# A change to a kernel

A Trainium2 kernel in raw Bass. Each change is traced through the code before it is run; then its result is given, and at the end why.

## The inputs

The reference program's inputs, by name, type and shape:

~~~text
x: float32 [8, 128, 512]
ctx_4096: float32 [8, 128, 512]
mask_BxSxS2_bk0: bool [8, 128, 128]
L0_attn_Wq: float32 [512, 512]
L0_attn_Wk: float32 [128, 512]
L0_attn_Wv: float32 [128, 512]
L0_attn_Wo: float32 [512, 512]
L0_xattn_position_bias: float32 [32, 128, 128]
L0_xattn_ln_weight: float32 [512]
L0_xattn_w_q: float32 [4096, 512]
L0_xattn_w_k: float32 [4096, 512]
L0_xattn_w_v: float32 [4096, 512]
L0_xattn_w_out: float32 [512, 4096]
L0_ffn_W_base: float32 [512, 512]
L0_ffn_b_base: float32 [512]
L0_ffn_lora_A: float32 [16, 8, 512]
L0_ffn_lora_B: float32 [16, 512, 8]
L0_ffn_router_W: float32 [16, 512]
L0_ffn_router_b: float32 [16]
L0_ffn_domain_prior: float32 [16]
L0_ffn_active: int32 [4]
~~~

## The kernel

This version passes the check below. Parts that the changes do not touch are left out, as marked.

~~~python
from contextlib import ExitStack
import numpy as np
import concourse.bass as bass
from concourse import mybir
ALU = mybir.AluOpType
ACT = mybir.ActivationFunctionType
AX_X = mybir.AxisListType.X
F32 = mybir.dt.float32
F32R = mybir.dt.float32r
I32 = mybir.dt.int32
U8 = mybir.dt.uint8
P = 128
B, T, D = 8, 128, 512
KC = D // P
H1, G1, DH1 = 32, 8, 16
R1 = H1 // G1
KV1 = G1 * DH1
STK = 4 * DH1
H2, DH2 = 32, 128
HG = 2
NG = H2 // HG
HALF = B // 2
TILES = 2 * HG
E, RK, EA = 16, 8, 4
LN_EPS = 1e-5
PRIOR_EPS = 1e-12
SCALING = 2.0
MASKED = -1.0e30
FLOOR = -1.0e29
PARTS = ((0, 0), (0, 1), (1, 0))
NE = E * RK + E
EXPERT_INPUTS = ("wbase", "war", "wB", "b_base")
def gate(nc, spare):
    nc.vector.memset(spare, 0.0)
class Chain:
    def __init__(self, eng, sem, start):
        self.eng, self.sem, self.start, self.n = eng, sem, start, 0
    def link(self, ins):
        self.n += 1
        ins.then_inc(self.sem, 1)
        self.eng.wait_ge(self.sem, self.start + self.n)
def build(nc, a):
    out_d = a["out"].rearrange("b t d -> (b t) d")
    with ExitStack() as whole:
        def sb(ctx, name, shape, dt=F32):
            return ctx.enter_context(nc.sbuf_tensor(name, shape, dt))
        def sem(name):
            return whole.enter_context(nc.semaphore(name))
        banks = [whole.enter_context(nc.psum_tensor(f"bank{i}", [P, 512], F32)) for i in range(8)]
        xnT = [sb(whole, f"xnT_{s}", [P, KC, B * T], F32R) for s in ("hi", "lo")]
        acc = sb(whole, "acc", [P, B, D])
        stage = sb(whole, "stage", [P, KC * B * T])
        ident = sb(whole, "ident", [P, P])
        spare = sb(whole, "spare", [P, 4])
        s_stage = self_attention(nc, a, whole, sb, sem, banks, xnT, acc, stage, ident, spare)
        cross_attention(nc, a, whole, sb, sem, banks, xnT, acc, stage, s_stage, ident, spare, out_d)
def f32(ap):
    return ap.bitcast(F32)
def at_least(eng, sem, value):
    if not isinstance(value, int) or value > 0:
        eng.wait_ge(sem, value)
def live(b):
    return not isinstance(b, int) or 0 <= b < B
def steps(eng, step):
    step(0, 0)
    step(1, 1)
    with eng.Fori(1, B // 2) as pair:
        step(2 * pair, 0)
        step(2 * pair + 1, 1)
    step(B, 0)
    step(B + 1, 1)
def self_attention(nc, a, whole, sb, sem, banks, xnT, acc, stage, ident, spare):
    with ExitStack() as ctx:
        NW = D + 2 * KV1 + D
# ... lines 75 to 86 left out
        q3 = sb(ctx, "q3", [P, H1, STK])
        k3 = sb(ctx, "k3", [P, G1, 2, STK])
        q3T = sb(ctx, "q3T", [P, 2, H1 // 2, T], F32R)
        k3T = sb(ctx, "k3T", [P, 2, G1, 2 * T], F32R)
        v1 = sb(ctx, "v1", [P, 2, G1, DH1 + 1])
        sm = sb(ctx, "sm1", [P, 2, R1, T])
        pr = sb(ctx, "pr1", [P, 2, R1, T])
        prT = sb(ctx, "prT1", [P, 2, R1, T])
        mx = sb(ctx, "mx1", [P, 2, R1])
        rs = sb(ctx, "rs1", [P, H1])
        on = sb(ctx, "on", [P, H1, DH1])
# ... lines 98 to 103 left out
        cols = sb(ctx, "cols1", [P, 4])
        QB, KVB, TA, SA, SB_, PT, O0, O1 = banks
        tb = [TA, QB]
        s_bank = [SA, SB_]
        o_bank = [O0, O1]
        HB = H1 // 2
        s_const, s_w, s_x, s_res = sem("a_const_in"), [sem(f"a_weights_in{i}") for i in range(2)], sem("a_xT_in"), sem("a_x_in")
# ... lines 111 to 114 left out
        s_rq, s_rk, s_rot, s_v1 = sem("a_q_turned"), sem("a_k_turned"), sem("a_rotated"), sem("a_v1")
# ... lines 116 to 118 left out
        s_pt, s_ptc, s_pv = sem("a_probs_transposed"), sem("a_prT"), sem("a_pv")
        s_rs, s_on, s_onT = sem("a_recip_sums"), sem("a_on"), sem("a_on_transposed")
        s_onhi, s_onlo, s_wout = sem("a_onT_hi"), sem("a_onT_lo"), sem("a_wout")
        s_y, s_bn, s_mv, s_r, s_x1, s_acc = (sem("a_" + n) for n in ("y", "bn", "mean_var", "inverse_roots", "x1", "acc"))
        s_xn, s_xnT, s_xnhi, s_xnlo = sem("a_xn"), sem("a_xn_transposed"), sem("a_xnT_hi"), sem("a_xnT_lo")
        c_pool = sem("a_pool_chain")
        block = ctx.enter_context(nc.Block())
        def tile(t, j, back):
            b = t - 1 if j >= back else t - 2
            return b, (j - back) % G1, b * G1 + (j - back) % G1
        @block.sync
        def _(sp):
            for c in range(KC):
                if c >= 2:
                    sp.wait_ge(s_wlo, c - 1)
                sp.dma_start(w_raw[c % 2][:], a["w1"][c]).then_inc(s_w[c % 2], 16)
                if c == 0:
                    sp.dma_start(xT_raw[:], a["xT"][0]).then_inc(s_x, 16)
                if c == 1:
                    sp.dma_start(ident[:], a["ident"]).then_inc(s_const, 16)
                    sp.dma_start(rope[:], a["rope"]).then_inc(s_const, 16)
                    sp.dma_start(causal[:], a["causal"]).then_inc(s_const, 16)
                    sp.dma_start(lnw[:], a["lnw"].partition_broadcast(P)).then_inc(s_const, 16)
            with sp.Fori(1, B) as b:
                sp.wait_ge(s_xlo, b)
                sp.dma_start(xT_raw[:], a["xT"][bass.ds(b, 1)].rearrange("b p c t -> p (b c) t")).then_inc(s_x, 16)
        @block.gpsimd
        def _(pool):
            nc.gpsimd.memset(minus_half[:], -0.5)
            nc.gpsimd.memset(eps[:], LN_EPS)
            nc.gpsimd.memset(v1[:], 1.0)
            nc.gpsimd.memset(q3[:], 0.0)
            nc.gpsimd.memset(k3[:], 0.0)
            nc.gpsimd.memset(f32(k3T[:]), 0.0).then_inc(s_fill, 1)
            pool.wait_ge(s_fill, 1)
            nc.gpsimd.dma_start(acc[:], a["x"]).then_inc(s_res, 16)
            nc.gpsimd.dma_start(stage[:], a["cT"]).then_inc(s_stage, 16)
            def step(t, par):
                for j in range(G1):
                    if live(t - 1):
                        n = (t - 1) * G1 + j
                        pool.wait_ge(s_mx, n + 1)
                        nc.gpsimd.tensor_tensor(sm[:, j % 2], sm[:, j % 2],
                                                mx[:, j % 2].rearrange("p (r one) -> p r one", one=1)
                                                .broadcast_to([P, R1, T]), ALU.subtract).then_inc(s_sub, 1)
                    if j == 0 and live(t):
                        pool.wait_ge(s_xhi, t + 1)
                        nc.gpsimd.tensor_tensor(xT[1][:], xT_raw[:], f32(xT[0][:]), ALU.subtract).then_inc(s_xlo, 1)
                    if j == 3 and live(t):
                        pool.wait_ge(s_rk, t + 1)
                        at_least(pool, s_k3lo, t)
                        nc.gpsimd.tensor_tensor(rot[:], rot_a[:], rot_b[:], ALU.add).then_inc(s_rot, 1)
                    if j == 4 and live(t - 2):
                        link = Chain(pool, c_pool, 4 * (t - 2))
                        pool.wait_ge(s_mv, t - 1)
                        link.link(nc.gpsimd.tensor_tensor(cols[:, 0:1], mv[:, 1:2], eps[:], ALU.add))
                        link.link(nc.gpsimd.tensor_tensor(cols[:, 0:1], cols[:, 0:1], minus_half[:], ALU.pow))
                        link.link(nc.gpsimd.tensor_tensor(cols[:, 1:2], cols[:, 0:1], cols[:, 0:1], ALU.mult))
                        nc.gpsimd.tensor_tensor(cols[:, 1:2], cols[:, 1:2], mv[:, 1:2], ALU.mult).then_inc(c_pool, 1)
                        assert link.n == 3
                        pool.wait_ge(c_pool, 4 * (t - 2) + 4)
                        nc.gpsimd.tensor_tensor(cols[:, 2:3], cols[:, 1:2], eps[:], ALU.add)\
                            .then_inc(s_r, 1)
                        pool.wait_ge(s_r, 2 * (t - 2) + 1)
                        nc.gpsimd.tensor_tensor(cols[:, 3:4], cols[:, 2:3], minus_half[:], ALU.pow).then_inc(s_r, 1)
                    if j == 5 and live(t):
                        pool.wait_ge(s_hi3, t + 1)
                        nc.gpsimd.tensor_tensor(q3[:, :, 2 * DH1:3 * DH1],
                                                rot[:, 0:D].rearrange("p (h d) -> p h d", d=DH1),
                                                q3[:, :, 0:DH1], ALU.subtract).then_inc(s_q3lo, 1)
                    if j == 5 and live(t - 2):
                        pool.wait_ge(s_x1, t - 1)
                        nc.gpsimd.tensor_tensor(acc[:, bass.ds(t - 2, 1), :].rearrange("p b d -> p (b d)"), x1[:],
                                                x1[:], ALU.add).then_inc(s_acc, 1)
            steps(pool, step)
        @block.scalar
        def _(act):
            for c in range(KC):
                act.wait_ge(s_w[c % 2], 16 * (c // 2) + 16)
                nc.scalar.copy(w[0][:, c], w_raw[c % 2][:]).then_inc(s_whi, 1)
            act.wait_ge(s_fill, 1)
            def step(t, par):
                for j in range(G1):
                    b, i, n = tile(t, j, 1)
                    if live(b):
                        act.wait_ge(s_sub, n + 1)
                        at_least(act, s_pt, n - 1)
                        nc.scalar.activation(pr[:, i % 2], sm[:, i % 2], ACT.Exp).then_inc(s_p, 1)
                    b, i, n = tile(t, j, 2)
                    if live(b):
                        act.wait_ge(s_pt, n + 1)
                        at_least(act, s_pv, n - 1)
                        nc.scalar.copy(prT[:, i % 2], PT[:].rearrange("p (r t) -> p r t", r=R1)).then_inc(s_ptc, 1)
                    if j == 0 and live(t):
                        act.wait_ge(s_x, 16 * t + 16)
                        at_least(act, s_kv, t)
                        nc.scalar.copy(xT[0][:], xT_raw[:]).then_inc(s_xhi, 1)
                    if j == 2 and live(t - 2):
                        act.wait_ge(s_onT, t - 1)
                        nc.scalar.copy(onT[0][:], TA[:].rearrange("p (c t) -> p c t", c=KC)).then_inc(s_onhi, 1)
                    if j == 4 and live(t):
                        act.wait_ge(s_rot, t + 1)
                        nc.scalar.copy(q3[:, :, 0:2 * DH1].bitcast(F32R).rearrange("p h (two d) -> p h two d", two=2),
                                       rot[:, 0:D].rearrange("p (h one d) -> p h one d", one=1, d=DH1)
                                       .broadcast_to([P, H1, 2, DH1]))
                        nc.scalar.copy(k3[:, :, 0, 0:DH1].bitcast(F32R),
                                       rot[:, D:D + KV1].rearrange("p (g d) -> p g d", d=DH1)).then_inc(s_hi3, 1)
                    if j == 6 and live(t - 2):
                        act.wait_ge(s_xnT, t - 1)
                        nc.scalar.copy(xnT[0][:, :, bass.ds((t - 2) * T, T)],
                                       KVB[:].rearrange("p (c t) -> p c t", c=KC)).then_inc(s_xnhi, 1)
                    if j >= 6 and live(t):
                        for m in (range(2) if j == 6 else range(2, 6)):
                            act.wait_ge(s_t3, 6 * t + m + 1)
                            src = tb[m % 2][:].rearrange("p (h t) -> p h t", h=4)
                            if m < 4:
                                nc.scalar.copy(q3T[:, par, 4 * m:4 * m + 4, :], src).then_inc(s_q3T, 1)
                                continue
                            g = slice(4 * (m - 4), 4 * (m - 4) + 4)
                            nc.scalar.copy(k3T[0:STK, par, g, 0:T], src[0:STK])
                            nc.scalar.copy(k3T[STK:P, par, g, T:2 * T], src[STK:P]).then_inc(s_k3T, 1)
            steps(act, step)
        @block.vector
        def _(dve):
            for c in range(KC):
                dve.wait_ge(s_whi, c + 1)
                nc.vector.tensor_tensor(w[1][:, c], w_raw[c % 2][:], f32(w[0][:, c]), ALU.subtract).then_inc(s_wlo, 1)
            dve.wait_ge(s_const, 64)
            dve.wait_ge(s_fill, 1)
            def turn(ps, lo, n, tab):
                half, nh = DH1 // 2, n // DH1
                src = ps[:, 0:n].rearrange("p (h d) -> p h d", d=DH1)
                ra = rot_a[:, lo:lo + n].rearrange("p (h d) -> p h d", d=DH1)
                rb = rot_b[:, lo:lo + n].rearrange("p (h d) -> p h d", d=DH1)
                def table(i, x, y):
                    return rope[:, tab + i:tab + i + 1, x:y].broadcast_to([P, nh, y - x])
                nc.vector.tensor_tensor(ra, src, table(0, 0, DH1), ALU.mult)
                nc.vector.tensor_tensor(rb[:, :, 0:half], src[:, :, half:DH1], table(1, 0, half), ALU.mult)
                return nc.vector.tensor_tensor(rb[:, :, half:DH1], src[:, :, 0:half], table(1, half, DH1), ALU.mult)
            def normalise(b, i):
                o = o_bank[i][:, 0:HB * (DH1 + 1)].rearrange("p (h d) -> p h d", d=DH1 + 1)
                hs = slice(i * HB, (i + 1) * HB)
                dve.wait_ge(s_pv, G1 * b + (i + 1) * G1 // 2)
                nc.vector.reciprocal(rs[:, hs], o[:, :, DH1]).then_inc(s_rs, 1)
                dve.wait_ge(s_rs, 2 * b + i + 1)
                nc.vector.tensor_tensor(on[:, hs, :], o[:, :, 0:DH1],
                                        rs[:, hs].rearrange("p (h one) -> p h one", one=1)
                                        .broadcast_to([P, HB, DH1]), ALU.mult).then_inc(s_on, 1)
            def step(t, par):
                for j in range(G1):
                    if live(t - 1):
                        n = (t - 1) * G1 + j
                        dve.wait_ge(s_s, n + 1)
                        at_least(dve, s_p, n - 1)
                        gate(nc, spare[:, j % 2:j % 2 + 1])
                        for r in range(R1):
                            ins = nc.vector.tensor_tensor_reduce(
                                sm[:, j % 2, r], s_bank[j % 2][:, r * T:(r + 1) * T], causal[:], 1.0, MASKED,
                                ALU.add, ALU.max, mx[:, j % 2, r:r + 1])
                        ins.then_inc(s_mx, 1)
                    if j == 1 and live(t - 2):
                        normalise(t - 2, 1)
                    if j == 2 and live(t):
                        dve.wait_ge(s_q, t + 1)
                        turn(QB, 0, D, 0).then_inc(s_rq, 1)
                    if j == 3 and live(t - 2):
                        dve.wait_ge(s_onhi, t - 1)
                        nc.vector.tensor_tensor(onT[1][:], TA[:].rearrange("p (c t) -> p c t", c=KC), f32(onT[0][:]),
                                                ALU.subtract).then_inc(s_onlo, 1)
                    if j == 3 and live(t):
                        dve.wait_ge(s_kv, t + 1)
                        turn(KVB, D, KV1, 2).then_inc(s_rk, 1)
                        nc.vector.tensor_copy(v1[:, par, :, 0:DH1],
                                              KVB[:, KV1:2 * KV1].rearrange("p (g d) -> p g d", d=DH1))\
                            .then_inc(s_v1, 1)
                    if j == 4 and live(t - 2):
                        dve.wait_ge(s_wout, t - 1)
                        at_least(dve, s_res, 16)
                        nc.vector.tensor_tensor(y[:], QB[:], acc[:, bass.ds(t - 2, 1), :].rearrange("p b d -> p (b d)"),
                                                ALU.add).then_inc(s_y, 1)
                        dve.wait_ge(s_y, t - 1)
                        nc.vector.bn_stats(st[:], y[:]).then_inc(s_bn, 1)
                        dve.wait_ge(s_bn, t - 1)
                        gate(nc, spare[:, 2:3])
                        nc.vector.bn_aggr(mv[:], st[:]).then_inc(s_mv, 1)
                    if j == 5 and live(t):
                        dve.wait_ge(s_hi3, t + 1)
                        nc.vector.tensor_copy(k3[:, :, 0, 2 * DH1:3 * DH1], k3[:, :, 0, 0:DH1])
                        nc.vector.tensor_tensor(k3[:, :, 0, DH1:2 * DH1],
                                                rot[:, D:D + KV1].rearrange("p (g d) -> p g d", d=DH1),
                                                k3[:, :, 0, 0:DH1], ALU.subtract).then_inc(s_k3a, 1)
                        dve.wait_ge(s_k3a, t + 1)
                        nc.vector.tensor_copy(k3[:, :, 1, 0:3 * DH1], k3[:, :, 0, 0:3 * DH1]).then_inc(s_k3lo, 1)
                    if j == 5 and live(t - 2):
                        dve.wait_ge(s_r, 2 * (t - 1))
                        nc.vector.tensor_scalar(x1[:], y[:], mv[:, 0:1], cols[:, 0:1], ALU.subtract, ALU.mult)\
                            .then_inc(s_x1, 1)
                        dve.wait_ge(s_x1, t - 1)
                        nc.vector.scalar_tensor_tensor(out=xn[:], in0=x1[:], scalar=cols[:, 3:4], in1=lnw[:],
                                                       op0=ALU.mult, op1=ALU.mult).then_inc(s_xn, 1)
                    if j == 6 and live(t - 1):
                        normalise(t - 1, 0)
                    if j == 7 and live(t - 2):
                        dve.wait_ge(s_xnhi, t - 1)
                        nc.vector.tensor_tensor(xnT[1][:, :, bass.ds((t - 2) * T, T)],
                                                KVB[:].rearrange("p (c t) -> p c t", c=KC),
                                                f32(xnT[0][:, :, bass.ds((t - 2) * T, T)]), ALU.subtract)\
                            .then_inc(s_xnlo, 1)
            steps(dve, step)
        @block.tensor
        def _(pe):
            pe.wait_ge(s_const, 64)
            pe.wait_ge(s_wlo, KC)
            def four(bank, blocks):
                for k, blk in enumerate(blocks):
                    ins = nc.tensor.transpose(bank[:, k * T:(k + 1) * T], blk, ident[:])
                return ins
            def x_times(bank, lo, n):
                return product(nc, bank[:, 0:n], [[(xT[p][:, c, :], w[q][:, c, lo:lo + n]) for c in range(KC)]
                                                  for p, q in PARTS])
            def stacks(t, m):
                if m == 0:
                    pe.wait_ge(s_q3lo, t + 1)
                    pe.wait_ge(s_k3lo, t + 1)
                    if live(t - 2):
                        pe.wait_ge(s_onlo, t - 1)
                if m == 1 and live(t - 2):
                    pe.wait_ge(s_y, t - 1)
                if m >= 2:
                    pe.wait_ge(s_q3T, 4 * t + m - 1)
                four(tb[m % 2], [q3[:, 8 * m + 2 * k:8 * m + 2 * k + 2, :].rearrange("p h s -> p (h s)") if m < 4 else
                                 k3[:, 4 * (m - 4) + k].rearrange("p two s -> p (two s)") for k in range(4)])\
                    .then_inc(s_t3, 1)
            def step(t, par):
                for j in range(G1):
                    if live(t - 1):
                        n = (t - 1) * G1 + j
                        if j == 0:
                            pe.wait_ge(s_q3T, 4 * t)
                            pe.wait_ge(s_k3T, 2 * t)
                        at_least(pe, s_mx, n - 1)
                        for k in range(2):
                            ins = nc.tensor.matmul(s_bank[j % 2][:, 2 * k * T:2 * (k + 1) * T],
                                                   q3T[:, 1 - par, 2 * j + k, :], k3T[:, 1 - par, j, :],
                                                   start=True, stop=True)
                        ins.then_inc(s_s, 1)
                    b, i, n = tile(t, j, 2)
                    if live(b):
                        pe.wait_ge(s_p, n + 1)
                        four(PT, [pr[:, i % 2, r] for r in range(R1)]).then_inc(s_pt, 1)
                    if j == 1 and live(t):
                        pe.wait_ge(s_xlo, t + 1)
                        x_times(QB, 0, D).then_inc(s_q, 1)
                    if j == 2 and live(t):
                        x_times(KVB, D, 2 * KV1).then_inc(s_kv, 1)
                    if j == 2 and live(t - 2):
                        pe.wait_ge(s_on, 2 * (t - 1))
                        four(TA, [on[:, 8 * c:8 * c + 8, :].rearrange("p h d -> p (h d)") for c in range(KC)])\
                            .then_inc(s_onT, 1)
                    if j == 3 and live(t - 2):
                        pe.wait_ge(s_onlo, t - 1)
                        if live(t):
                            pe.wait_ge(s_rq, t + 1)
                        product(nc, QB[:], [[(onT[p][:, c, :], w[q][:, c, NW - D:]) for c in range(KC)]
                                            for p, q in PARTS]).then_inc(s_wout, 1)
                    if j == 6 and live(t - 2):
                        pe.wait_ge(s_xn, t - 1)
                        if live(t):
                            pe.wait_ge(s_v1, t + 1)
                        four(KVB, [xn[:, c * P:(c + 1) * P] for c in range(KC)]).then_inc(s_xnT, 1)
                    if j == 6 and live(t):
                        for m in range(2):
                            stacks(t, m)
                    if j == 7 and live(t):
                        for m in range(2, 6):
                            stacks(t, m)
                    if live(b):
                        pe.wait_ge(s_ptc, n + 1)
                        if i in (0, G1 // 2):
                            at_least(pe, s_on, 2 * b - 1 + 2 * i // G1)
                            pe.wait_ge(s_v1, b + 1)
                        for r in range(R1):
                            h = R1 * i + r
                            col = (h % HB) * (DH1 + 1)
                            ins = nc.tensor.matmul(o_bank[h // HB][:, col:col + DH1 + 1], prT[:, i % 2, r],
                                                   v1[:, par if j < 2 else 1 - par, i, :],
                                                   start=True, stop=True)
                        ins.then_inc(s_pv, 1)
            steps(pe, step)
    return s_stage
def product(nc, out, parts, start=True):
    pairs = [p for part in parts for p in part]
    for i, (lhs, rhs) in enumerate(pairs):
        ins = nc.tensor.matmul(out, lhs, rhs, start=start and i == 0, stop=i == len(pairs) - 1)
    return ins
def cross_attention(nc, a, whole, sb, sem, banks, xnT, acc, stage, s_stage, ident, spare, out_d):
    with ExitStack() as ctx:
# ... lines 416 to 430 left out
        pr = sb(ctx, "pr", [P, 2, HALF, T])
        prT = sb(ctx, "prT", [P, HALF, T])
        mx = sb(ctx, "mx", [P, 2, HALF])
        nmx = sb(ctx, "nmx", [P, 2, HALF])
# ... lines 435 to 437 left out
        S = banks[0:2]
        PQ, PK, PT, PO = banks[2:6]
        PX = banks[6:8]
# ... lines 441 to 472 left out
        XT, AR, UT, BASE = [PQ, PK], S, PT, [PO, PX[0], PX[1]]
# ... lines 474 to 482 left out
        SOFT = 6
# ... lines 484 to 496 left out
        s_t, s_prT, s_pv = sem("b_probs_transposed"), sem("b_prT"), sem("b_pv")
# ... lines 498 to 500 left out
        DVE_CHAIN = 3
        block = ctx.enter_context(nc.Block())
        def one(ap, g):
            return ap[bass.ds(g, 1)]
        def groups(eng, step):
            step(0, True, False)
            with eng.Fori(1, NG - 1) as g:
                step(g, False, False)
            step(NG - 1, False, True)
        def old_out(g, s, first):
            if first:
                return None
            return (B * (g - 1), B * (g - 1) + HALF, B * (g - 1) + HALF, B * g)[s]
        @block.sync
        def _(sp):
            def load_qk(i, g):
                sp.dma_start(qk_raw[i][:], one(a["wqk"], g)[:, :, i].rearrange("g p q c j -> p (g q) c j"))\
                    .then_inc(s_qk_in[i], 16)
            def load_v(g):
                sp.dma_start(v_raw[:], one(a["wv"], g).rearrange("g p c j -> p (g c) j")).then_inc(s_v_in, 16)
            def load_o(g):
                sp.dma_start(o_raw[:], one(a["wo"], g).rearrange("g p i n -> p (g i) n")).then_inc(s_o_in, 16)
            def load_bias(g):
                sp.dma_start(bias[:], one(a["bias"], g).rearrange("g p i k -> p (g i) k")).then_inc(s_bias_in, 16)
            load_qk(0, 0)
            load_v(0)
            load_qk(1, 0)
            sp.dma_start(mask8[:], a["mask"]).then_inc(s_mask_in, 16)
            load_bias(0)
            load_o(0)
            for n0 in ("router_b", "prior", "iota"):
                sp.dma_start(small[n0][:], a[n0]).then_inc(e_small, 16)
            sp.dma_start(active[:], a["active"].partition_broadcast(P)).then_inc(e_act_in, 16)
            sp.wait_ge(s_clo, KC)
            at = 0
            for name in EXPERT_INPUTS:
                n = a[name].shape[1]
                sp.dma_start(stage[:, at:at + n], a[name]).then_inc(s_experts_in, 16)
                at += n
            with sp.Fori(0, NG - 1) as g:
                sp.wait_ge(s_wv, g + 1)
                load_v(g + 1)
                sp.wait_ge(s_wqk[0], g + 1)
                load_qk(0, g + 1)
                sp.wait_ge(s_wqk[1], g + 1)
                load_qk(1, g + 1)
                sp.wait_ge(s_wo, g + 1)
                load_o(g + 1)
                sp.wait_ge(s_bm, TILES * g + TILES)
                load_bias(g + 1)
            for b in range(B):
                sp.wait_ge(e_o, b + 1)
                sp.dma_start(out_d[b * T:(b + 1) * T, :], acc[:, b]).then_inc(e_st, 16)
            sp.wait_ge(e_st, 16 * B)
        @block.gpsimd
        def _(pool):
            def bias_mask(g, s, first):
                n = TILES * g + s
                if s == 0:
                    pool.wait_ge(s_bias_in, 16 * g + 16)
                if not first or s >= 2:
                    pool.wait_ge(s_nm, n - 1)
                nc.gpsimd.tensor_tensor(bm[:, s % 2], mask[:, HALF * (s // HG):HALF * (s // HG + 1), :],
                                        bias[:, s % HG:s % HG + 1, :].broadcast_to([P, HALF, T]), ALU.add)\
                    .then_inc(s_bm, 1)
            def rstd_x(p):
                pool.wait_ge(e_mvx, 2 * p + 2)
                nc.gpsimd.tensor_tensor(rstx[:, 2 * p:2 * p + 2], mvx[:, 2 * p:2 * p + 2, 1], eps[:], ALU.add)\
                    .then_inc(e_vex, 1)
                pool.wait_ge(e_vex, p + 1)
                nc.gpsimd.tensor_tensor(rstx[:, 2 * p:2 * p + 2], rstx[:, 2 * p:2 * p + 2], minus_half[:], ALU.pow)\
                    .then_inc(e_rx, 1)
            def add_bias(b):
                pool.wait_ge(e_x2, b + 1)
                nc.gpsimd.tensor_tensor(acc[:, b], x2[:, b % 2], b_base, ALU.add).then_inc(e_xb, 1)
            def rstd_y(b):
                pool.wait_ge(e_mvy, b + 1)
                nc.gpsimd.tensor_tensor(rsty[:, b:b + 1], mvy[:, b, 1:2], eps[:, 0:1], ALU.add).then_inc(e_vey, 1)
                pool.wait_ge(e_vey, b + 1)
                nc.gpsimd.tensor_tensor(rsty[:, b:b + 1], rsty[:, b:b + 1], minus_half[:, 0:1], ALU.pow)\
                    .then_inc(e_pwy, 1)
                pool.wait_ge(e_pwy, b + 1)
                nc.gpsimd.tensor_scalar(nmry[:, b:b + 1], mvy[:, b, 0:1], rsty[:, b:b + 1], -1.0, ALU.mult, ALU.mult)\
                    .then_inc(e_ry, 1)
            nc.gpsimd.memset(eps[:], LN_EPS)
            nc.gpsimd.memset(minus_half[:], -0.5).then_inc(e_half, 1)
            pool.wait_ge(e_half, 1)
            pool.wait_ge(s_mask, 1)
            for s in range(TILES):
                bias_mask(0, s, True)
            with pool.Fori(1, NG) as g:
                for s in range(TILES):
                    bias_mask(g, s, False)
            pool.wait_ge(s_experts_in, 16 * len(EXPERT_INPUTS))
            rstd_x(0)
            add_bias(0)
            add_bias(1)
            rstd_x(1)
            add_bias(2)
            add_bias(3)
            rstd_x(2)
            add_bias(4)
            add_bias(5)
            rstd_x(3)
            rstd_y(0)
            rstd_y(1)
            add_bias(6)
            add_bias(7)
            for b in range(2, B):
                rstd_y(b)
        @block.scalar
        def _(act):
            def hi_qk(i, g, first=False):
                act.wait_ge(s_qk_in[i], 16 * g + 16)
                if not first:
                    act.wait_ge(s_k, TILES * g - 1 + i)
                nc.scalar.copy(wqk[i][0][:], qk_raw[i][:]).then_inc(s_wqk_h[i], 1)
            def hi_v(g, first=False):
                act.wait_ge(s_v_in, 16 * g + 16)
                if not first:
                    act.wait_ge(s_v, B * g)
                nc.scalar.copy(wv[0][:], v_raw[:]).then_inc(s_wv_h, 1)
            def hi_o(g, first):
                act.wait_ge(s_o_in, 16 * g + 16)
                if not first:
                    act.wait_ge(s_out, B * g)
                nc.scalar.copy(wo[0][:], o_raw[:]).then_inc(s_wo_h, 1)
            def copy_qk(n, m):
                act.wait_ge(s_q, n + 1)
                nc.scalar.copy(qT[:, m % 2], PQ[:]).then_inc(s_qT, 1)
                act.wait_ge(s_k, n + 1)
                nc.scalar.copy(kT[:, m % 2], PK[:]).then_inc(s_kT, 1)
            def copy_v(c, b, used):
                act.wait_ge(s_v, c + 1)
                if used is not None:
                    act.wait_ge(s_pv, used)
                nc.scalar.copy(v[:, b, :], PX[b % 2][:, 0:HG * DH2]).then_inc(s_vc, 1)
            def exps(n, s, first):
                act.wait_ge(s_nm, n + 1)
                if not first or s >= 2:
                    act.wait_ge(s_t, n - 1)
                for k in range(HALF):
                    e = nc.scalar.activation(pr[:, s % 2, k], sm[:, s % 2, k], ACT.Exp,
                                             bias=nmx[:, s % 2, k:k + 1], accum_out=sums[:, s % 2, k:k + 1])
                e.then_inc(s_e, 1)
            def copy_prT(n, first):
                act.wait_ge(s_t, n + 1)
                if not first:
                    act.wait_ge(s_pv, n)
                nc.scalar.copy(prT[:], PT[:].rearrange("p (b t) -> p b t", b=HALF)).then_inc(s_prT, 1)
            def at_hi(n, s, used):
                act.wait_ge(s_pv, n + 1)
                if used is not None:
                    act.wait_ge(s_out, used)
                nc.scalar.copy(at[0][:, s // HG, s % HG], PO[:]).then_inc(s_ah, 1)
            def hi_x2(b):
                act.wait_ge(e_xt, b + 1)
                nc.scalar.copy(xnT[0][:, :, b * T:(b + 1) * T], XT[b % 2][:].rearrange("p (c t) -> p c t", c=KC))\
                    .then_inc(e_xh, 1)
            def exp_alpha(p):
                act.wait_ge(e_lg, p + 1)
                nc.scalar.activation(alpha[:], logit[:], ACT.Exp).then_inc(e_e, 1)
            def copy_uT(p):
                act.wait_ge(e_ut, p + 1)
                nc.scalar.copy(uT, UT[:, 0:2 * T]).then_inc(e_uc, 1)
            def last_norm(b):
                act.wait_ge(e_ry, b + 1)
                nc.scalar.activation(acc[:, b], y2[:, b % 2], ACT.Identity, bias=nmry[:, b:b + 1],
                                     scale=rsty[:, b:b + 1]).then_inc(e_o, 1)
            def step(g, first, last):
                for s in range(TILES):
                    n = TILES * g + s
                    if s == 2:
                        if not last:
                            hi_v(g + 1)
                        hi_o(g, first)
                        if not last:
                            hi_qk(0, g + 1)
                    if s == 3 and not last:
                        hi_qk(1, g + 1)
                    if s == 1 and last:
                        act.wait_ge(s_experts_in, 16 * len(EXPERT_INPUTS))
                        act.wait_ge(s_k, TILES * NG - 2)
                        for c in range(KC):
                            nc.scalar.copy(wb[0][:, c], wb_raw[:, c]).then_inc(e_wbh, 1)
                    if s == 3 and last:
                        act.wait_ge(s_k, TILES * NG)
                        act.wait_ge(s_v, B * NG)
                        nc.scalar.copy(war[0], war_raw).then_inc(e_warh, 1)
                    exps(n, s, first)
                    if not (last and s == TILES - 1):
                        copy_qk(n + 1, s + 1)
                    prev = not (first and s == 0)
                    if prev:
                        copy_prT(n - 1, first and s == 1)
                    b = (HALF + 2 * s) % B
                    has_v = not (last and s >= 2)
                    used = (None if first else TILES * g) if s < 2 else TILES * g + 2
                    if has_v:
                        copy_v(2 * n + HALF, b, used)
                    if prev:
                        at_hi(n - 1, (s - 1) % TILES, old_out(g, s, first))
                    if has_v:
                        copy_v(2 * n + HALF + 1, b + 1, used)
                if last:
                    n = TILES * NG
                    copy_prT(n - 1, False)
                    at_hi(n - 1, TILES - 1, B * (NG - 1))
                    for b in range(4):
                        hi_x2(b)
                    exp_alpha(0)
                    copy_uT(0)
                    hi_x2(4)
                    hi_x2(5)
                    exp_alpha(1)
                    copy_uT(1)
                    hi_x2(6)
                    hi_x2(7)
                    last_norm(0)
                    last_norm(1)
                    exp_alpha(2)
                    copy_uT(2)
                    last_norm(2)
                    last_norm(3)
                    exp_alpha(3)
                    copy_uT(3)
                    for b in range(4, B):
                        last_norm(b)
# ... lines 729 to 741 left out
        def _(dve):
            def lo(parts, raw, s_h, s_done, count):
                dve.wait_ge(s_h, count)
                nc.vector.tensor_tensor(parts[1][:], raw[:], f32(parts[0][:]), ALU.subtract).then_inc(s_done, 1)
            def masked_scores(n, s, first, link):
                dve.wait_ge(s_s, n + 1)
# ... lines 748 to 757 left out
            def normalise(n, s, link):
                dve.wait_ge(s_e, n + 1)
                link.link(nc.vector.tensor_scalar(rsum[:, s % 2], sums[:, s % 2], 0.5, None, ALU.max))
                link.link(nc.vector.reciprocal(rsum[:, s % 2], rsum[:, s % 2]))
                nc.vector.tensor_tensor(pr[:, s % 2], pr[:, s % 2],
                                        rsum[:, s % 2].rearrange("p (b one) -> p b one", one=1)
                                        .broadcast_to([P, HALF, T]), ALU.mult).then_inc(s_p, 1)
            def at_lo(n, s):
                dve.wait_ge(s_ah, n + 1)
                nc.vector.tensor_tensor(at[1][:, s // HG, s % HG], PO[:], f32(at[0][:, s // HG, s % HG]),
                                        ALU.subtract).then_inc(s_al, 1)
            def accumulate(n, j, b):
                dve.wait_ge(s_out, 2 * n - HALF + j + 1)
                dve.wait_ge(s_acc, 2 * n - HALF)
                nc.vector.tensor_tensor(acc[:, b], acc[:, b], PX[b % 2][:], ALU.add).then_inc(s_acc, 1)
            def stats_x(b):
                dve.wait_ge(s_acc, B * (NG - 1) + b + 1)
                nc.vector.bn_stats(stx[:, b], acc[:, b]).then_inc(e_bnx, 1)
                dve.wait_ge(e_bnx, b + 1)
                gate(nc, spare[:, 2:3])
                nc.vector.bn_aggr(mvx[:, b], stx[:, b]).then_inc(e_mvx, 1)
            def norm_x(b):
                dve.wait_ge(e_rx, b // 2 + 1)
                if b >= 2:
                    dve.wait_ge(e_xt, b - 1)
                    dve.wait_ge(e_xb, b - 1)
                nc.vector.tensor_scalar(x2[:, b % 2], acc[:, b], mvx[:, b, 0:1], rstx[:, b:b + 1], ALU.subtract,
                                        ALU.mult).then_inc(e_x2, 1)
            def lo_x2(b):
                tok = slice(b * T, (b + 1) * T)
                dve.wait_ge(e_xh, b + 1)
                nc.vector.tensor_tensor(xnT[1][:, :, tok], XT[b % 2][:].rearrange("p (c t) -> p c t", c=KC),
                                        f32(xnT[0][:, :, tok]), ALU.subtract).then_inc(e_xl, 1)
            def wide(ap, n):
                return ap.rearrange("p (one e) -> p one e", one=1).broadcast_to([P, 2, n])
            def tall(ap):
                return ap.rearrange("p (i one) -> p i one", one=1).broadcast_to([P, 2, E])
            def soft(p):
# ... lines 796 to 799 left out
                link.link(nc.vector.tensor_reduce(nmax[:], logit[:], AX_X, ALU.max))
                nc.vector.tensor_tensor(logit[:], logit[:], tall(nmax[:]), ALU.subtract).then_inc(e_lg, 1)
                dve.wait_ge(e_e, p + 1)
                link.link(nc.vector.tensor_tensor(alpha[:], alpha[:], wide(count[:], E), ALU.mult))
# ... lines 804 to 813 left out
            def sum_y(b):
# ... lines 815 to 823 left out
                nc.vector.bn_aggr(mvy[:, b], sty[:, b]).then_inc(e_mvy, 1)
            def step(g, first, last):
                for s in range(TILES):
                    n = TILES * g + s
# ... lines 828 to 838 left out
                    if s == 3 and last:
                        dve.wait_ge(e_warh, 1)
                        nc.vector.tensor_tensor(war[1], war_raw, f32(war[0]), ALU.subtract).then_inc(e_war, 1)
                        stats_x(0)
                        stats_x(1)
# ... lines 844 to 910 left out
            for c in range(KC):
                dve.wait_ge(s_chi, c + 1)
                nc.vector.tensor_tensor(cT[1][:, c, :], stage[:, c * B * T:(c + 1) * B * T], f32(cT[0][:, c, :]),
                                        ALU.subtract).then_inc(s_clo, 1)
            lo(wv, v_raw, s_wv_h, s_wv, 1)
            lo(wqk[1], qk_raw[1], s_wqk_h[1], s_wqk[1], 1)
            groups(dve, step)
        @block.tensor
        def _(pe):
            def project_qk(g, m, start=False):
                i, half = m % HG, m // HG
                tok = slice(half * HALF * T, (half + 1) * HALF * T)
                pe.wait_ge(s_wqk[i], g + 1)
                product(nc, PQ[:], [[(wqk[i][p][:, 0, c], xnT[q][:, c, tok]) for c in range(KC)] for p, q in PARTS])\
                    .then_inc(s_q, 1)
                if start:
                    pe.wait_ge(s_clo, KC)
                product(nc, PK[:], [[(wqk[i][p][:, 1, c], cT[q][:, c, tok]) for c in range(KC)] for p, q in PARTS])\
                    .then_inc(s_k, 1)
            def project_v(b):
                product(nc, PX[b % 2][:, 0:HG * DH2],
                        [[(cT[p][:, c, b * T:(b + 1) * T], wv[q][:, c, :]) for c in range(KC)] for p, q in PARTS])\
                    .then_inc(s_v, 1)
            def scores(n, s, first):
                pe.wait_ge(s_kT, n + 1)
                if not first or s >= 2:
                    pe.wait_ge(s_nm, n - 1)
                for k in range(HALF):
                    tok = slice(k * T, (k + 1) * T)
                    ins = nc.tensor.matmul(S[s % 2][:, tok], qT[:, s % 2, tok], kT[:, s % 2, tok],
                                           start=True, stop=True)
                ins.then_inc(s_s, 1)
            def transposes(n, s):
                pe.wait_ge(s_p, n + 1)
                for k in range(HALF):
                    ins = nc.tensor.transpose(PT[:, k * T:(k + 1) * T], pr[:, s % 2, k], ident[:])
                ins.then_inc(s_t, 1)
            def pv(n, s, v_ready, first):
# ... lines 949 to 953 left out
                for k in range(HALF):
                    ins = nc.tensor.matmul(PO[:, k * T:(k + 1) * T], v[:, half * HALF + k, i * DH2:(i + 1) * DH2],
                                           prT[:, k], start=True, stop=True)
                ins.then_inc(s_pv, 1)
            def output(b, half):
                tok = slice((b - half * HALF) * T, (b - half * HALF + 1) * T)
                product(nc, PX[b % 2][:], [[(at[p][:, half, i, tok], wo[q][:, i, :]) for i in range(HG)]
                                           for p, q in PARTS]).then_inc(s_out, 1)
            def transpose_x2(b):
                pe.wait_ge(e_x2, b + 1)
                if b < 2:
                    pe.wait_ge(s_qT if b == 0 else s_kT, TILES * NG)
                else:
                    pe.wait_ge(e_xl, b - 1)
                for c in range(KC):
                    ins = nc.tensor.transpose(XT[b % 2][:, c * T:(c + 1) * T], x2[:, b % 2, c * P:(c + 1) * P], ident[:])
                ins.then_inc(e_xt, 1)
            def x2_times(out, b, w, stop):
                pairs = [(xnT[p][:, c, b * T:(b + 1) * T], w[q][:, c, :]) for p, q in PARTS for c in range(KC)]
                for i, (lhs, rhs) in enumerate(pairs):
                    ins = nc.tensor.matmul(out, lhs, rhs, start=i == 0, stop=stop and i == len(pairs) - 1)
                return ins
# ... lines 976 to 996 left out
            def transpose_u(p):
                pe.wait_ge(e_u, p + 1)
                if p == 0:
                    pe.wait_ge(s_prT, TILES * NG)
                else:
                    pe.wait_ge(e_uc, p)
                for i in range(2):
                    ins = nc.tensor.transpose(UT[:, i * T:(i + 1) * T], u[:, i].rearrange("p e r -> p (e r)"), ident[:])
                ins.then_inc(e_ut, 1)
            def experts_b(b):
                pe.wait_ge(e_uc, b // 2 + 1)
                nc.tensor.matmul(BASE[b % 3][:], uT[:, (b % 2) * T:(b % 2 + 1) * T], wB, start=False, stop=True)\
                    .then_inc(e_base, 1)
            def step(g, first, last):
                for s in range(TILES):
                    n = TILES * g + s
# ... lines 1013 to 1020 left out
                    for j in range(2):
                        if has_v:
                            b = (HALF + 2 * s + j) % B
                            pe.wait_ge(s_wv, g + 1 if s < 2 else g + 2)
                            if had_out:
                                pe.wait_ge(s_acc, 2 * n - 5 + j)
# ... lines 1027 to 1107 left out
def kernel(x, ctx_4096, mask_BxSxS2_bk0, L0_attn_Wq, L0_attn_Wk, L0_attn_Wv, L0_attn_Wo, L0_xattn_position_bias,
# ... lines 1109 to 1113 left out
    def arr(v):
        return np.asarray(v)
    def rows(v):
        return np.broadcast_to(v, (P, v.shape[0]))
    def chunks(wt):
        return wt.reshape(KC, P, -1).transpose(1, 0, 2)
    def tokens(v):
        return v.reshape(B, T, KC, P).transpose(0, 3, 2, 1)
    def heads(wm):
        return wm.T.reshape(KC, P, NG, HG, DH2).transpose(2, 1, 0, 3, 4)
# ... lines 1124 to 1152 left out
    ins, aps = {}, {}
    for name, v in arrays.items():
        ins[f"in_{name}"] = np.ascontiguousarray(v)
        aps[name] = nc.dram_tensor(f"in_{name}", v.shape, mybir.dt.from_np(v.dtype), kind="ExternalInput").ap()
    aps["out"] = nc.dram_tensor("out_0", (B, T, D), F32, kind="ExternalOutput").ap()
# ... lines 1158 to 1161 left out
~~~

## The check

Each version is built for the chip and then run in the instruction-level simulator with its race detector on. The run must end, and the outputs must be finite and agree with the reference within bounds. A version can fail by a data race, a semaphore race, a deadlock, NaN or inf, wrong values, a read of memory that it has not written, or a refusal by the build. The simulator fills memory that was never written with NaN and refuses most reads of bytes that still belong to an earlier tile.

## Change 1, to the kernel above

~~~diff
--- before.py
+++ after.py
@@ -62,9 +62,9 @@
 def live(b):
     return not isinstance(b, int) or 0 <= b < B
 def steps(eng, step):
-    step(0, 0)
-    step(1, 1)
-    with eng.Fori(1, B // 2) as pair:
+    for t in range(4):
+        step(t, t % 2)
+    with eng.Fori(2, B // 2) as pair:
         step(2 * pair, 0)
         step(2 * pair + 1, 1)
     step(B, 0)
@@ -168,7 +168,7 @@
                         pool.wait_ge(s_rk, t + 1)
                         at_least(pool, s_k3lo, t)
                         nc.gpsimd.tensor_tensor(rot[:], rot_a[:], rot_b[:], ALU.add).then_inc(s_rot, 1)
-                    if j == 4 and live(t - 2):
+                    if j == 5 and live(t - 2):
                         link = Chain(pool, c_pool, 4 * (t - 2))
                         pool.wait_ge(s_mv, t - 1)
                         link.link(nc.gpsimd.tensor_tensor(cols[:, 0:1], mv[:, 1:2], eps[:], ALU.add))
@@ -186,7 +186,7 @@
                         nc.gpsimd.tensor_tensor(q3[:, :, 2 * DH1:3 * DH1],
                                                 rot[:, 0:D].rearrange("p (h d) -> p h d", d=DH1),
                                                 q3[:, :, 0:DH1], ALU.subtract).then_inc(s_q3lo, 1)
-                    if j == 5 and live(t - 2):
+                    if j == 6 and live(t - 2):
                         pool.wait_ge(s_x1, t - 1)
                         nc.gpsimd.tensor_tensor(acc[:, bass.ds(t - 2, 1), :].rearrange("p b d -> p (b d)"), x1[:],
                                                 x1[:], ALU.add).then_inc(s_acc, 1)
@@ -213,7 +213,7 @@
                         act.wait_ge(s_x, 16 * t + 16)
                         at_least(act, s_kv, t)
                         nc.scalar.copy(xT[0][:], xT_raw[:]).then_inc(s_xhi, 1)
-                    if j == 2 and live(t - 2):
+                    if j == 3 and live(t - 2):
                         act.wait_ge(s_onT, t - 1)
                         nc.scalar.copy(onT[0][:], TA[:].rearrange("p (c t) -> p c t", c=KC)).then_inc(s_onhi, 1)
                     if j == 4 and live(t):
@@ -223,7 +223,7 @@
                                        .broadcast_to([P, H1, 2, DH1]))
                         nc.scalar.copy(k3[:, :, 0, 0:DH1].bitcast(F32R),
                                        rot[:, D:D + KV1].rearrange("p (g d) -> p g d", d=DH1)).then_inc(s_hi3, 1)
-                    if j == 6 and live(t - 2):
+                    if j == 7 and live(t - 2):
                         act.wait_ge(s_xnT, t - 1)
                         nc.scalar.copy(xnT[0][:, :, bass.ds((t - 2) * T, T)],
                                        KVB[:].rearrange("p (c t) -> p c t", c=KC)).then_inc(s_xnhi, 1)
@@ -264,6 +264,10 @@
                 nc.vector.tensor_tensor(on[:, hs, :], o[:, :, 0:DH1],
                                         rs[:, hs].rearrange("p (h one) -> p h one", one=1)
                                         .broadcast_to([P, HB, DH1]), ALU.mult).then_inc(s_on, 1)
+            def lo_xn(b):
+                dve.wait_ge(s_xnhi, b + 1)
+                nc.vector.tensor_tensor(xnT[1][:, :, bass.ds(b * T, T)], KVB[:].rearrange("p (c t) -> p c t", c=KC),
+                                        f32(xnT[0][:, :, bass.ds(b * T, T)]), ALU.subtract).then_inc(s_xnlo, 1)
             def step(t, par):
                 for j in range(G1):
                     if live(t - 1):
@@ -276,12 +280,14 @@
                                 sm[:, j % 2, r], s_bank[j % 2][:, r * T:(r + 1) * T], causal[:], 1.0, MASKED,
                                 ALU.add, ALU.max, mx[:, j % 2, r:r + 1])
                         ins.then_inc(s_mx, 1)
-                    if j == 1 and live(t - 2):
+                    if j == 0 and live(t - 3):
+                        lo_xn(t - 3)
+                    if j == 2 and live(t - 2):
                         normalise(t - 2, 1)
                     if j == 2 and live(t):
                         dve.wait_ge(s_q, t + 1)
                         turn(QB, 0, D, 0).then_inc(s_rq, 1)
-                    if j == 3 and live(t - 2):
+                    if j == 4 and live(t - 2):
                         dve.wait_ge(s_onhi, t - 1)
                         nc.vector.tensor_tensor(onT[1][:], TA[:].rearrange("p (c t) -> p c t", c=KC), f32(onT[0][:]),
                                                 ALU.subtract).then_inc(s_onlo, 1)
@@ -291,7 +297,7 @@
                         nc.vector.tensor_copy(v1[:, par, :, 0:DH1],
                                               KVB[:, KV1:2 * KV1].rearrange("p (g d) -> p g d", d=DH1))\
                             .then_inc(s_v1, 1)
-                    if j == 4 and live(t - 2):
+                    if j == 5 and live(t - 2):
                         dve.wait_ge(s_wout, t - 1)
                         at_least(dve, s_res, 16)
                         nc.vector.tensor_tensor(y[:], QB[:], acc[:, bass.ds(t - 2, 1), :].rearrange("p b d -> p (b d)"),
@@ -309,22 +315,17 @@
                                                 k3[:, :, 0, 0:DH1], ALU.subtract).then_inc(s_k3a, 1)
                         dve.wait_ge(s_k3a, t + 1)
                         nc.vector.tensor_copy(k3[:, :, 1, 0:3 * DH1], k3[:, :, 0, 0:3 * DH1]).then_inc(s_k3lo, 1)
-                    if j == 5 and live(t - 2):
+                    if j == 6 and live(t - 2):
                         dve.wait_ge(s_r, 2 * (t - 1))
                         nc.vector.tensor_scalar(x1[:], y[:], mv[:, 0:1], cols[:, 0:1], ALU.subtract, ALU.mult)\
                             .then_inc(s_x1, 1)
                         dve.wait_ge(s_x1, t - 1)
                         nc.vector.scalar_tensor_tensor(out=xn[:], in0=x1[:], scalar=cols[:, 3:4], in1=lnw[:],
                                                        op0=ALU.mult, op1=ALU.mult).then_inc(s_xn, 1)
-                    if j == 6 and live(t - 1):
+                    if j == 7 and live(t - 1):
                         normalise(t - 1, 0)
-                    if j == 7 and live(t - 2):
-                        dve.wait_ge(s_xnhi, t - 1)
-                        nc.vector.tensor_tensor(xnT[1][:, :, bass.ds((t - 2) * T, T)],
-                                                KVB[:].rearrange("p (c t) -> p c t", c=KC),
-                                                f32(xnT[0][:, :, bass.ds((t - 2) * T, T)]), ALU.subtract)\
-                            .then_inc(s_xnlo, 1)
             steps(dve, step)
+            lo_xn(B - 1)
         @block.tensor
         def _(pe):
             pe.wait_ge(s_const, 64)
@@ -365,23 +366,39 @@
                     b, i, n = tile(t, j, 2)
                     if live(b):
                         pe.wait_ge(s_p, n + 1)
+                        at_least(pe, s_ptc, n)
                         four(PT, [pr[:, i % 2, r] for r in range(R1)]).then_inc(s_pt, 1)
+                    b, i, n = tile(t, j, 3)
+                    if live(b):
+                        pe.wait_ge(s_ptc, n + 1)
+                        if i in (0, G1 // 2):
+                            at_least(pe, s_on, 2 * b - 1 + 2 * i // G1)
+                            pe.wait_ge(s_v1, b + 1)
+                        for r in range(R1):
+                            h = R1 * i + r
+                            col = (h % HB) * (DH1 + 1)
+                            ins = nc.tensor.matmul(o_bank[h // HB][:, col:col + DH1 + 1], prT[:, i % 2, r],
+                                                   v1[:, par if j < 3 else 1 - par, i, :],
+                                                   start=True, stop=True)
+                        ins.then_inc(s_pv, 1)
                     if j == 1 and live(t):
                         pe.wait_ge(s_xlo, t + 1)
                         x_times(QB, 0, D).then_inc(s_q, 1)
                     if j == 2 and live(t):
+                        if live(t - 3):
+                            pe.wait_ge(s_xnlo, t - 2)
                         x_times(KVB, D, 2 * KV1).then_inc(s_kv, 1)
-                    if j == 2 and live(t - 2):
+                    if j == 3 and live(t - 2):
                         pe.wait_ge(s_on, 2 * (t - 1))
                         four(TA, [on[:, 8 * c:8 * c + 8, :].rearrange("p h d -> p (h d)") for c in range(KC)])\
                             .then_inc(s_onT, 1)
-                    if j == 3 and live(t - 2):
+                    if j == 4 and live(t - 2):
                         pe.wait_ge(s_onlo, t - 1)
                         if live(t):
                             pe.wait_ge(s_rq, t + 1)
                         product(nc, QB[:], [[(onT[p][:, c, :], w[q][:, c, NW - D:]) for c in range(KC)]
                                             for p, q in PARTS]).then_inc(s_wout, 1)
-                    if j == 6 and live(t - 2):
+                    if j == 7 and live(t - 2):
                         pe.wait_ge(s_xn, t - 1)
                         if live(t):
                             pe.wait_ge(s_v1, t + 1)
@@ -392,18 +409,6 @@
                     if j == 7 and live(t):
                         for m in range(2, 6):
                             stacks(t, m)
-                    if live(b):
-                        pe.wait_ge(s_ptc, n + 1)
-                        if i in (0, G1 // 2):
-                            at_least(pe, s_on, 2 * b - 1 + 2 * i // G1)
-                            pe.wait_ge(s_v1, b + 1)
-                        for r in range(R1):
-                            h = R1 * i + r
-                            col = (h % HB) * (DH1 + 1)
-                            ins = nc.tensor.matmul(o_bank[h // HB][:, col:col + DH1 + 1], prT[:, i % 2, r],
-                                                   v1[:, par if j < 2 else 1 - par, i, :],
-                                                   start=True, stop=True)
-                        ins.then_inc(s_pv, 1)
             steps(pe, step)
     return s_stage
 def product(nc, out, parts, start=True):
~~~

### Trace

1. Hunks in order.
- `steps`: t = 0..3 unrolled, `Fori(2, 4)` gives t = 4..7 in a register, then t = 8, 9.
- Pool: rstd chain j 4→5 (`cols`, `mv`, `s_mv`, `s_r`); `acc` write j 5→6 (`x1`, `s_x1`).
- ACT: `onT[0]` copy from TA j 2→3; `xnT[0]` copy from KVB j 6→7.
- DVE: new `lo_xn(b)` (KVB, `xnT[1]`, `s_xnhi`, `s_xnlo`) at j = 0 for t−3 and once after `steps`; `normalise(t-2, 1)` j 1→2; `onT[1]` j 3→4; `y` and statistics j 4→5; `x1`/`xn` j 5→6; `normalise(t-1, 0)` j 6→7; old j = 7 block removed.
- PE: `at_least(pe, s_ptc, n)` before `four(PT, ...)`; PV block moved up with `tile(t, j, 3)` and `j < 3`; `s_xnlo` wait before `x_times(KVB)`; TA transposes j 2→3; QB product j 3→4; KVB transposes j 6→7.

2. Liveness. `live` is true for any register value. In the loop t−3 = 1..4, t−2 = 2..5, t = 4..7, all inside 0..7. `par` is still t mod 2. `lo_xn` runs for b = 0 at t = 3, b = 1..4 in the loop, b = 5, 6 at t = 8, 9, and b = 7 after `steps`: eight calls in order. The last waits `s_xnhi` ≥ 8, given by ACT at t = 9, j = 7.

3. PV coverage. `tile(t, j, 3)` gives b = t−2, i = 5, 6, 7 for j = 0..2 and b = t−1, i = 0..4 for j = 3..7. First tile: t = 1, j = 3, n = 0. Last: t = 9, j = 2, b = 7, n = 63. Batch b's values sit in `v1[:, b % 2]`; b = t−2 has parity `par`, b = t−1 has `1 - par`, which matches `par if j < 3 else 1 - par`.

4. Can DVE overwrite `v1[:, par]` at j = 3 while PV of batch t−2 still reads it? The last such PV is now at PE j = 2. The DVE copy follows `dve.wait_ge(s_kv, t + 1)`, incremented on the last matmul of `x_times(KVB)`, issued after the PV block in the same j. The Trainium skill, TensorE: Matmul & The Clock Gate, states that matmuls start and end in program order, so the increment covers the PV reads.

5. PT. The moved PV block took with it `wait_ge(s_ptc, n + 1)`, which used to stand between ACT's read of PT and the next transposes. Transposes of tile n now wait `s_ptc` ≥ n, the copy of tile n−1; n = 0 has no earlier reader and is skipped. At t = 4, j = 2: n = 24, wait 24, given by ACT's copy of tile 23 at j = 1. The bank is never shared.

6. `prT`. ACT's copy of tile n into slot i % 2 waits `s_pv` ≥ n−1, the PV of tile n−2, same slot. That PV runs at PE j−1 while the copy runs at ACT j, so the wait points backward. PV of tile n waits `s_ptc` ≥ n+1. Both directions hold.

7. O0, O1. `normalise(b, 0)` at step b+1, j = 7 waits `s_pv` ≥ 8b+4 (tile 3, PE j = 6). `normalise(b, 1)` at step b+2, j = 2 waits 8b+8 (tile 7, PE j = 2). `s_on` counts 2b+1, 2b+2 in that order. PV i = 0 of batch b (step b+1, j = 3) waits 2b−1, which is `normalise(b-1, 0)` from step b, j = 7. PV i = 4 (step b+1, j = 7) waits 2b, `normalise(b-1, 1)` from j = 2 of that step. For b = 1: values 1 and 2. During `normalise(b, 0)` PE writes O1 only.

8. `on`. `four(TA, on...)` at PE j = 3 waits `s_on` ≥ 2(t−1), both halves of batch t−2. The next write, `normalise(t-1, 0)` at j = 7, follows `s_pv` from PE j = 6, later in PE order than those transposes.

9. TA. Before j = 3, the last reader is ACT's m = 4 copy of step t−1, covered by `pe.wait_ge(s_k3T, 2 * t)` at j = 0. At t = 9 that wait is absent, but step 8 has no stacks; the last reader is DVE's `onT[1]` at step 8, and `s_on` ≥ 16 comes from a later DVE instruction. The Trainium skill, PSUM — Partial Sum Buffer, gives the VectorE and ScalarE queues as strict FIFO and engine-attached increments as firing on completion. ACT then DVE read TA ordered by `s_onhi`; `stacks` m = 0 waits `s_onlo`.

10. QB. The j = 4 product waits `s_rq` ≥ t+1; DVE reads at j = 5 after `s_wout`; `stacks` m = 1 waits `s_y` ≥ t−1. At t = 9, `s_onlo` ≥ 8 follows step 8's `y` read, which DVE itself waited out with `s_y`.

11. KVB, the longest-lived change. Sequence: `four(KVB)` at step t−1, j = 7; ACT copy after `s_xnT`; `lo_xn(t-3)` at step t, j = 0 after `s_xnhi` ≥ t−2; `x_times(KVB)` at j = 2. Could the matmul overwrite first? `pe.wait_ge(s_xnlo, t - 2)`: at t = 3 value 1, at t = 7 value 5, exactly `lo_xn(t-3)`. At t = 2 the last reader is the `v1` copy of step 1, before the `s_k3lo` that PE awaited. `four(KVB)` at j = 7 waits `s_v1` ≥ t+1; at t = 8, 9 the last reader is `lo_xn` at j = 0, ahead of `s_xn` at j = 6 on DVE. `xnT[0]` of batch b is written by ACT before `s_xnhi`.

12. LayerNorm buffers. Pool rewrites `cols` after `s_mv`, which follows the previous step's DVE reads. DVE rewrites `x1` after `s_r` ≥ 2(t−1), from Pool's j = 5, a whole step after Pool's earlier `x1` read. `xn` is rewritten after `s_s` waits of a step later than PE's transposes. `acc[t-2]` is read at DVE j = 5 and written by Pool after `s_x1`.

13. Is there a cycle? Step t = 4. PE j2 PV → DVE j2 normalise → PE j3 TA → ACT j3 `s_onhi` → DVE j4 `s_onlo` → PE j4 `s_wout` → DVE j5 `s_mv` → Pool j5 `s_r` → DVE j6 `s_xn` → PE j7 `s_xnT` → ACT j7 → DVE j0 of t = 5 → PE j2. Each engine's own work ahead of those points needs only earlier items: DVE j needs PE j scores (first in j) and ACT j−1's Exp; PE j transposes need ACT j−1. Pool's `s_q3lo` now follows the chain at j = 5; its consumer is `stacks` at PE j = 6, and `s_mv` needs PE only through its j = 5 scores. `s_k3lo` at DVE j5 needs `s_hi3` from ACT j4. PE m = 4 waits `s_q3T` ≥ 19, ACT's m = 2 copy, behind the `xnT[0]` copy, whose `s_xnT` PE gave before m = 2. Every edge points forward.

14. Build. No new buffer or semaphore. `lo_xn` has one PSUM input and one SBUF input on VectorE, 4-byte types, shapes [128, 4, 128]. The hand-over to `cross_attention` rests on the exit of `nc.Block()`, whose code is not printed; the change removes no wait there.

15. No fault was found on any schedule. The riskiest new access is the deferred KVB read in `lo_xn`, closed by `pe.wait_ge(s_xnlo, t - 2)`; next is the PT write, closed by `at_least(pe, s_ptc, n)`. The version is expected to pass.

Verdict before the run: it passes the check (chance of passing: 88 in 100).

### Result

The version passed the check. It also gave the right result on a Trainium2 chip.

## Why change 1 passed

A near version failed with a data race:

~~~text
PsumBankConflict: PSUM bank conflict (core 0): Activation READ(bank5) and the earlier PE WRITE(bank5) both use PSUM bank 5, partitions 0-31, and nothing orders them: the earlier instruction is PE instruction #88 and engine Activation is only synchronized with PE instructions through #70.
Prior Instruction I-1736 :  PE Matmult out=[dt.float32@bank5_set+384:[[512, 128], [1, 128]]] in=[dt.float32@ident_set:[[128, 128], [1, 128]], dt.float32@pr1_set+896:[[1024, 128], [1, 128]]] start_tensor_calc=True stop_tensor_calc=True is_transpose=True tile_size=(128, 128) tile_position=(0, 0)  update:S[a_probs_transposed]++1
[cut]
~~~

From that version to this one:

~~~diff
--- before.py
+++ after.py
@@ -367,4 +367,5 @@
                     if live(b):
                         pe.wait_ge(s_p, n + 1)
+                        at_least(pe, s_ptc, n)
                         four(PT, [pr[:, i % 2, r] for r in range(R1)]).then_inc(s_pt, 1)
                     b, i, n = tile(t, j, 3)
~~~

The place that the near version's run tests is bank PT (`banks[5]`), written by `four(PT, [pr[:, i % 2, r] ...])` and read by ACT's copy into `prT`. In the old code the PV block for tile n waited `s_ptc` ≥ n+1 at the end of the same j, so the next transposes always followed ACT's read. With PV moved to `tile(t, j, 3)` and placed after the transposes, that wait comes one tile late: the transposes of tile n would be covered only up to the copy of tile n−2. `at_least(pe, s_ptc, n)` restores the order to the copy of tile n−1.

The near version lacks that line. Its message names an Activation READ of bank5 and the last transpose of a tile, reading `pr1_set+896` (slot 1, r = 3: 512 + 384) and incrementing `a_probs_transposed`. That is an odd tile. With one count per matmul or transpose, PE issues 48 in step 0; the last transpose of tile 0 is then #70 and that of tile 1 is #88, the two numbers in the message, so tile 1's write stands against ACT's copy of tile 0.

The rule comes from the message and from the Trainium skill, PSUM — Partial Sum Buffer: two engines on one bank and quadrant must be ordered, here by a semaphore; if they access it at once, the chip raises a collision error and reads can be wrong. The near version on a chip: not run.

The trace in hindsight. Step 5 decided it: it saw that the `s_ptc` wait left with the moved PV block and that `at_least(pe, s_ptc, n)` replaces it; its count at t = 4, j = 2 (n = 24) recounts correctly. Step 12 has two slips that leave its result standing. Its reason for `xn` fails at t = 9: `live(t - 1)` is false there and DVE has no `s_s` wait. That rewrite is ordered after step 8's transposes by the wait of `lo_xn(6)` on `s_xnhi` ≥ 7, which follows `s_xnT`. Pool's j = 5 also comes seven slots, not a whole step, after its `x1` read at j = 6 of the step before. Step 14 rested on the exit of `nc.Block()`, whose code is not printed; the pass and the right result on the chip settle that for these runs. Step 15 ranked PT second behind the KVB read; the near version's run shows the PT line is needed, while removing `pe.wait_ge(s_xnlo, t - 2)` is not run.

To carry over. When a block moves to a later pipeline slot in raw Bass, list the waits it carries and check which other accesses they were ordering; a single-buffered PSUM bank needs its writer to wait for the previous tile's read.
